# Moving the last column block of the adjacency transpose from TensorE to a blocked load and a VectorE transpose, with paired adjacency reloads

A Trainium2 kernel in raw Bass, reviewed for correctness before it was run.

## The reference

~~~python
import numpy as np
import jax
import jax.numpy as jnp
def _softmax(x, axis=-1):
    return jax.nn.softmax(x, axis=axis)
def _gelu(x):
    return jax.nn.gelu(x, approximate=True)
def _silu(x):
    return jax.nn.silu(x)
def _sigmoid(x):
    return jax.nn.sigmoid(x)
def _layernorm(x, axis=-1, eps=1e-05):
    m = jnp.mean(x, axis=axis, keepdims=True)
    v = jnp.var(x, axis=axis, keepdims=True)
    return (x - m) / jnp.sqrt(v + eps)
def _scatter_add(tgt, idx, src, axis=0):
    return tgt.at[idx].add(src)
def _segment_sum(src, seg, n):
    return jax.ops.segment_sum(src, seg, n)
kernel_name = 'mk_adj_preln_d1_adj_r2_6c73da'
def setup_inputs(seed: int=0):
    np.random.seed(seed)
    _w = jnp.asarray
    def _rec_inputs():
        import jax
        import jax.numpy as jnp
        _gk = jax.random.key(seed)
        x = -0.0005207 + 1.001 * jax.random.normal(jax.random.fold_in(_gk, 1), (16, 512, 128), jnp.float32)
        _a = jax.random.bernoulli(jax.random.fold_in(_gk, 2), 0.03125, (16, 512, 512))
        _a = jnp.logical_or(_a, jnp.swapaxes(_a, -1, -2))
        _a = jnp.logical_or(_a, jnp.eye(512, dtype=bool))
        _af = _a.astype(jnp.float32)
        _af = _af * jax.random.uniform(jax.random.fold_in(_gk, 3), (16, 512, 512), jnp.float32, 0.05, 1)
        adj = _af
        return (x, adj)
    x, adj = _rec_inputs()
    def _L0_gnn_setup():
        import jax, jax.numpy as jnp
        import numpy as np
        B, N, F = (8, 512, 128)
        OUT, REL = (128, 16)
        NADJ = 7
        key = jax.random.key(seed)
        k0, k1, k2, k3, k4 = jax.random.split(key, 5)
        features = jax.random.normal(k0, (B, N, F), dtype=jnp.float32)
        A1 = jax.random.uniform(k1, (B, N, N), dtype=jnp.float32)
        A2 = jax.random.uniform(k2, (B, N, N), dtype=jnp.float32)
        W = jax.random.normal(k3, (NADJ, F + REL, OUT), dtype=jnp.float32) * 0.05
        W_edges = jnp.ones((NADJ, REL), dtype=jnp.float32)
        b = jax.random.uniform(k4, (N, OUT), dtype=jnp.float32, minval=-0.05, maxval=0.05)
        return {'features': features, 'A1': A1, 'A2': A2, 'W': W, 'W_edges': W_edges, 'b': b}
    _L0_gnn_all = _L0_gnn_setup()
    _L0_gnn_in = {k: v for k, v in _L0_gnn_all.items() if k in ('W', 'W_edges', 'b')}
    del _L0_gnn_all
    return {'x': x, 'adj': adj, 'L0_gnn_W': _L0_gnn_in['W'], 'L0_gnn_W_edges': _L0_gnn_in['W_edges'], 'L0_gnn_b': _L0_gnn_in['b']}
def reference(x, adj, L0_gnn_W, L0_gnn_W_edges, L0_gnn_b):
    import jax
    import jax.numpy as jnp
    def _L0_gnn_ref(features, A1, A2, W, W_edges, b):
        import jax, jax.numpy as jnp
        import numpy as np
        B, N, F = (8, 512, 128)
        OUT, REL = (128, 16)
        NADJ = 7
        eye = jnp.zeros_like(A1) + jnp.eye(N, dtype=A1.dtype)
        shifted = jnp.roll(eye, 1, axis=0)
        A_fwd = [A1, A2, shifted]
        A_list = A_fwd + [jnp.swapaxes(a, 1, 2) for a in A_fwd]
        A_list.append(eye)
        A = jnp.stack(A_list, axis=0)
        HW = jnp.einsum('bnf,rfo->rbno', features, W[:, :F]) + jnp.einsum('rd,rdo->ro', W_edges, W[:, F:])[:, None, None, :]
        AHW = jnp.einsum('rbnm,rbmo->rbno', A, HW)
        out = jnp.max(AHW, axis=0) + b
        return out
    h = jnp.maximum(_layernorm(x, axis=-1), 0.0)
    x = x + _L0_gnn_ref(h, adj, adj, L0_gnn_W, L0_gnn_W_edges, L0_gnn_b)
    return x
_drawn_inputs = setup_inputs
def setup_inputs(seed=0):
    import zlib
    import numpy as np
    out = dict(_drawn_inputs(seed))
    spreads = {'L0_gnn_W_edges': (1.0, 0.2)}
    factors = {'L0_gnn_b': 8.0}
    for name, (base, spread) in spreads.items():
        noise = np.random.default_rng([zlib.crc32(name.encode()), seed]).standard_normal(out[name].shape)
        drawn = base * np.exp(spread * noise) if base else spread * noise
        out[name] = jnp.asarray(drawn.astype(out[name].dtype))
    for name, factor in factors.items():
        out[name] = (out[name] * factor).astype(out[name].dtype)
    return out
~~~

## The kernel before

This version passed the check below.

~~~python
from contextlib import ExitStack
import concourse.bass as bass
from concourse import mybir
def gnn_layer(nc, x, adj, W, W_edges, bias, out):
    fp32 = mybir.dt.float32
    fp32r = mybir.dt.float32r
    ALU = mybir.AluOpType
    ACT = mybir.ActivationFunctionType
    B, N, F = x.shape
    R, FE, O = W.shape
    REL = FE - F
    P = 128
    C = N // P
    EPS = 1e-5
    W_DVE = R // 2
    WARM = 8
    FWD, BWD, EYE = (0, 1), (3, 4), (2, 5, 6)
    ORDER = (*EYE, *FWD, *BWD)
    BANK = {EYE[0]: 0, EYE[1]: 1, FWD[0]: 2, FWD[1]: 0, BWD[0]: 2, BWD[1]: 0, EYE[2]: 1}
    SUMS_BANK = 1
    S = 2 * C
    Q = 32
    G = P // Q
    PAIRS = B // 2
    HALF = N // 2
    ctx = ExitStack()
    with ctx:
        def sb(name, shape, dt=fp32):
            return ctx.enter_context(nc.sbuf_tensor(name, shape, dt))
        def bank(name):
            return ctx.enter_context(nc.psum_tensor(name, [P, N], fp32))
        def sem(name):
            return ctx.enter_context(nc.semaphore(name))
        def pair(make, name, *args):
            return [make(f"{name}{q}", *args) for q in range(2)]
        ident = sb("ident", [P, P])
        minus_half, eps, minus_one = (sb(s, [P, C]) for s in ("minus_half", "eps", "minus_one"))
        w_sb = sb("w_sb", [P, R, O])
        w_hi = sb("w_hi", [P, R, O], fp32r)
        w_lo = sb("w_lo", [P, R, O], fp32r)
        we_sb = sb("we_sb", [R * REL, O])
        wedge = sb("wedge", [R * REL, 1])
        own_relation = sb("own_relation", [R * REL, R])
        wedge_cols = sb("wedge_cols", [R * REL, R])
        c_col = sb("c_col", [P, R])
        bias_sb = sb("bias_sb", [P, N])
        warm = sb("warm", [P, N], fp32r)
        a_sb = pair(sb, "a_sb", [P, C, N])
        a_hi = pair(sb, "a_hi", [P, C, N], fp32r)
        a_lo = pair(sb, "a_lo", [P, C, N], fp32r)
        at_hi = pair(sb, "at_hi", [P, C, N], fp32r)
        at_lo = pair(sb, "at_lo", [P, C, N], fp32r)
        x_sb = pair(sb, "x_sb", [P, C, F])
        xp_sb = sb("xp_sb", [P, N])
        xb_sb = pair(sb, "xb_sb", [P, N])
        h_sb = pair(sb, "h_sb", [P, C, F])
        h_hi = pair(sb, "h_hi", [P, C, F], fp32r)
        h_lo = pair(sb, "h_lo", [P, C, F], fp32r)
        ht_hi = pair(sb, "ht_hi", [P, N], fp32r)
        ht_lo = pair(sb, "ht_lo", [P, N], fp32r)
        stats = pair(sb, "stats", [P, C, 6])
        mean_var = pair(sb, "mean_var", [P, C, 2])
        var_eps = pair(sb, "var_eps", [P, C])
        neg_mean = pair(sb, "neg_mean", [P, C])
        rstd = pair(sb, "rstd", [P, C])
        shift = pair(sb, "shift", [P, C])
        sums = pair(sb, "sums", [P, 2, C])
        sum_rows = pair(sb, "sum_rows", [S, P])
        sum_all = pair(sb, "sum_all", [P, 2, N])
        fwd_hi = sb("fwd_hi", [P, N], fp32r)
        fwd_lo = sb("fwd_lo", [P, N], fp32r)
        bwd_hi = sb("bwd_hi", [P, N], fp32r)
        bwd_lo = sb("bwd_lo", [P, N], fp32r)
        best = pair(sb, "best", [P, N])
        turned = pair(sb, "turned", [P, N])
        o_sb = pair(sb, "o_sb", [P, N])
        at_ps = pair(bank, "at_ps")
        turn_ps = bank("turn_ps")
        fwd_ps = bank("fwd_ps")
        bwd_ps = bank("bwd_ps")
        rel_ps = [bank(f"rel_ps{i}") for i in range(3)]
        sums_dram = [nc.dram_tensor(f"sums_dram{q}", [S, P], fp32, kind="Internal").ap() for q in range(2)]
        def at_bank(b, i):
            return rel_ps[i] if isinstance(b, int) and b == 0 and i < 2 else at_ps[i % 2]
        w_loaded, we_loaded, wedge_loaded, bias_loaded = (
            sem(s) for s in ("w_loaded", "we_loaded", "wedge_loaded", "bias_loaded"))
        a_loaded = [[sem(f"a_loaded{q}_{j}") for j in range(C)] for q in range(2)]
        x_loaded, xp_loaded = pair(sem, "x_loaded"), sem("xp_loaded")
        out_stored = pair(sem, "out_stored")
        sums_stored, sums_spread = pair(sem, "sums_stored"), pair(sem, "sums_spread")
        ident_zeroed, ident_ready, consts_ready = sem("ident_zeroed"), sem("ident_ready"), sem("consts_ready")
        warm_zeroed = sem("warm_zeroed")
        own_relation_ready, wedge_cols_ready = sem("own_relation_ready"), sem("wedge_cols_ready")
        h0_ready, h0_hi_ready, h0_lo_ready = sem("h0_ready"), sem("h0_hi_ready"), sem("h0_lo_ready")
        c_multiplied, c_ready = sem("c_multiplied"), sem("c_ready")
        w_hi_ready, w_lo_ready = sem("w_hi_ready"), sem("w_lo_ready")
        bn_done, mean_var_ready, ve_ready, rstd_ready, shift_ready = (
            sem(s) for s in ("bn_done", "mean_var_ready", "ve_ready", "rstd_ready", "shift_ready"))
        h_ready, h_hi_ready, h_lo_ready = sem("h_ready"), sem("h_hi_ready"), sem("h_lo_ready")
        h_turned, ht_hi_ready, ht_lo_ready = sem("h_turned"), sem("ht_hi_ready"), sem("ht_lo_ready")
        a_hi_ready = [sem(f"a_hi_ready{j}") for j in range(C)]
        a_lo_ready = [sem(f"a_lo_ready{j}") for j in range(C)]
        a_turned = [sem(f"a_turned{i}") for i in range(C)]
        at_hi_ready = [sem(f"at_hi_ready{i}") for i in range(C)]
        at_lo_ready = [sem(f"at_lo_ready{i}") for i in range(C)]
        sums_turned, sum_rows_ready = sem("sums_turned"), sem("sum_rows_ready")
        xb_ready = sem("xb_ready")
        fwd_done, fwd_hi_ready, fwd_lo_ready = sem("fwd_done"), sem("fwd_hi_ready"), sem("fwd_lo_ready")
        bwd_done, bwd_hi_ready, bwd_lo_ready = sem("bwd_done"), sem("bwd_hi_ready"), sem("bwd_lo_ready")
        filled = {r: sem(f"filled{r}") for r in (*FWD, *BWD)}
        rel_done = [sem(f"rel_done{r}") for r in range(R)]
        joined = [sem(f"joined{r}") for r in range(R)]
        best_turned, out_ready = sem("best_turned"), sem("out_ready")
        half_filled, half_done, half_joined, half_stored = (
            sem(s) for s in ("half_filled", "half_done", "half_joined", "half_stored"))
        half_turned, half_out_ready = pair(sem, "half_turned"), pair(sem, "half_out_ready")
        def wait(eng, semaphore, count):
            if not isinstance(count, int) or count > 0:
                eng.wait_ge(semaphore, count)
        def after(k, q):
            return (k, 1) if q == 0 else (k + 1, 0)
        def before(k, q):
            return (k, 0) if q == 1 else (k - 1, 1)
        def is_batch(b, n):
            return isinstance(b, int) and b == n
        def rel_bank(b, r):
            return rel_ps[2] if isinstance(b, int) and b == 0 and r == EYE[1] else rel_ps[BANK[r]]
        def later_batches(eng, step):
            step(0, 1, 2)
            with eng.Fori(1, PAIRS - 1) as k:
                step(k, 0, 2)
                step(k, 1, 2)
            step(PAIRS - 1, 0, 1)
            step(PAIRS - 1, 1, 0)
        def by_blocks(nodes):
            return nodes.rearrange("(c n) (g f) -> g n c f", n=Q, f=Q)
        def store_half(queue, half, blocks):
            cols = slice(half * HALF, (half + 1) * HALF)
            queue.wait_ge(half_out_ready[half], 1)
            for g in blocks:
                queue.dma_start(by_blocks(out[B - 1, cols, :])[g],
                                o_sb[1][g * Q:(g + 1) * Q, cols].rearrange("n (c f) -> n c f", f=Q)
                                ).then_inc(half_stored, 16)
        block = ctx.enter_context(nc.Block())
        @block.sync
        def _(sp):
            def load_x(k, q):
                sp.dma_start(x_sb[q][:], x[2 * k + q, :, :].rearrange("(j p) f -> p j f", p=P)).then_inc(x_loaded[q], 16)
            def load_by_blocks(to, nodes, loaded):
                for g in range(G):
                    sp.dma_start(to[g * Q:(g + 1) * Q, :].rearrange("n (c f) -> n c f", f=Q),
                                 by_blocks(nodes)[g]).then_inc(loaded, 16)
            def store_by_blocks(nodes, held, stored):
                for g in range(G):
                    sp.dma_start(by_blocks(nodes)[g],
                                 held[g * Q:(g + 1) * Q, :].rearrange("n (c f) -> n c f", f=Q)).then_inc(stored, 16)
            def load_a(k, q, j):
                sp.dma_start(a_sb[q][:, j, :], adj[2 * k + q, j * P:(j + 1) * P, :]).then_inc(a_loaded[q][j], 16)
            def reload_x(k, q):
                sp.wait_ge(h_ready, 2 * k + q + 1)
                load_x(k + 1, q)
            def load_xp(k, q):
                wait(sp, xb_ready, 2 * k + q)
                load_by_blocks(xp_sb, x[2 * k + q, :, :], xp_loaded)
            def reload_a(k, q):
                b = 2 * k + q
                sp.wait_ge(a_turned[C - 1], b + 1)
                for j in range(C):
                    sp.wait_ge(a_lo_ready[j], b + 1)
                    load_a(k + 1, q, j)
            def spread_sums(k, q):
                b = 2 * k + q
                sp.wait_ge(sum_rows_ready, b + 1)
                sp.dma_start(sums_dram[q][:, :], sum_rows[q][:]).then_inc(sums_stored[q], 16)
                if is_batch(b, 0):
                    load_by_blocks(bias_sb, bias, bias_loaded)
                sp.wait_ge(sums_stored[q], 16 * (k + 1))
                sp.dma_start(sum_all[q][:].rearrange("p t n -> p (t n)"),
                             sums_dram[q].rearrange("s p -> (s p)").unsqueeze(0).to_broadcast([P, 2 * N])
                             ).then_inc(sums_spread[q], 16)
            def store(k, q):
                sp.wait_ge(out_ready, 2 * k + q + 1)
                store_by_blocks(out[2 * k + q, :, :], o_sb[q], out_stored[q])
            def step(k, q, more, stored=True):
                sums_first = is_batch(2 * k + q, 0) or is_batch(2 * k + q, B - 1)
                if sums_first:
                    spread_sums(k, q)
                if more:
                    reload_x(k, q)
                    reload_a(k, q)
                if stored:
                    store(k - 1, q)
                if not sums_first:
                    spread_sums(k, q)
                load_xp(k, q)
            load_x(0, 0)
            for j in range(C):
                load_a(0, 0, j)
            sp.wait_ge(a_loaded[0][0], 16)
            load_x(0, 1)
            sp.dma_start(w_sb[:], W[:, 0:F, :].rearrange("r f o -> f r o")).then_inc(w_loaded, 16)
            for j in range(C):
                load_a(0, 1, j)
            sp.dma_start(we_sb[:], W[:, F:FE, :]).then_inc(we_loaded, 16)
            with nc.allow_non_contiguous_dma(reason="a few hundred bytes, once"):
                sp.dma_start(wedge[:], W_edges.rearrange("r (d one) -> (r d) one", one=1)).then_inc(wedge_loaded, 16)
            step(0, 0, True, stored=False)
            step(0, 1, True, stored=False)
            with sp.Fori(1, PAIRS - 1) as k:
                step(k, 0, True)
                step(k, 1, True)
            step(PAIRS - 1, 0, False)
            step(PAIRS - 1, 1, False)
            store(PAIRS - 1, 0)
            for half in range(2):
                store_half(sp, half, range(0, G // 2))
            sp.wait_ge(out_stored[0], G * 16 * PAIRS)
            sp.wait_ge(out_stored[1], G * 16 * (PAIRS - 1))
            sp.wait_ge(half_stored, 2 * G * 16)
        @block.gpsimd
        def _(pool):
            def reciprocal_std(k, q):
                b = 2 * k + q
                pool.wait_ge(mean_var_ready, b + 1)
                wait(pool, h_ready, b - 1)
                pool.tensor_tensor(var_eps[q][:], mean_var[q][:, :, 1], eps[:], ALU.add)
                pool.tensor_tensor(neg_mean[q][:], mean_var[q][:, :, 0], minus_one[:], ALU.mult).then_inc(ve_ready, 1)
                pool.wait_ge(ve_ready, b + 1)
                pool.tensor_tensor(rstd[q][:], var_eps[q][:], minus_half[:], ALU.pow).then_inc(rstd_ready, 1)
                pool.wait_ge(rstd_ready, b + 1)
                pool.tensor_tensor(shift[q][:], neg_mean[q][:], rstd[q][:], ALU.mult).then_inc(shift_ready, 1)
            def split_a(k, q, j):
                b = 2 * k + q
                pool.wait_ge(a_hi_ready[j], b + 1)
                wait(pool, bwd_done, b - 1)
                pool.tensor_tensor(a_lo[q][:, j, :], a_sb[q][:, j, :], a_hi[q][:, j, :].bitcast(fp32),
                                   ALU.subtract).then_inc(a_lo_ready[j], 1)
            def split_h(k, q):
                b = 2 * k + q
                pool.wait_ge(h_hi_ready, b + 1)
                wait(pool, fwd_done, b - 1)
                wait(pool, bwd_done, b - 1)
                pool.tensor_tensor(h_lo[q][:], h_sb[q][:], h_hi[q][:].bitcast(fp32),
                                   ALU.subtract).then_inc(h_lo_ready, 1)
            def add_bias(k, q):
                b = 2 * k + q
                pool.wait_ge(xp_loaded, G * 16 * (b + 1))
                wait(pool, out_ready, b - 1)
                pool.tensor_tensor(xb_sb[q][:], xp_sb[:], bias_sb[:], ALU.add).then_inc(xb_ready, 1)
            def finish(k, q):
                b = 2 * k + q
                pool.wait_ge(best_turned, b + 1)
                pool.wait_ge(xb_ready, b + 1)
                wait(pool, out_stored[q], G * 16 * k)
                pool.tensor_tensor(o_sb[q][:], turned[q][:], xb_sb[q][:], ALU.add).then_inc(out_ready, 1)
            def first_step():
                ahead = (0, 1)
                split_a(0, 0, 2)
                split_a(0, 0, 3)
                reciprocal_std(*ahead)
                pool.wait_ge(w_hi_ready, 1)
                pool.tensor_tensor(w_lo[:, W_DVE:, :], w_sb[:, W_DVE:, :], w_hi[:, W_DVE:, :].bitcast(fp32),
                                   ALU.subtract).then_inc(w_lo_ready, 1)
            def step(k, q, left):
                if is_batch(2 * k + q, 1):
                    split_a(k, q, 0)
                    reciprocal_std(*after(k, q))
                    split_a(k, q, 1)
                    split_a(k, q, 2)
                    split_a(k, q, 3)
                    pool.wait_ge(bias_loaded, G * 16)
                else:
                    if left:
                        reciprocal_std(*after(k, q))
                    split_a(k, q, 2)
                    split_a(k, q, 3)
                    finish(k - 1, q)
                add_bias(*before(k, q))
                if left:
                    ahead = after(k, q)
                    split_h(*ahead)
                    split_a(*ahead, 0)
                    split_a(*ahead, 1)
            pool.memset(ident[:], 0.0).then_inc(ident_zeroed, 1)
            pool.memset(minus_half[:], -0.5)
            pool.memset(eps[:], EPS)
            pool.memset(minus_one[:], -1.0).then_inc(consts_ready, 1)
            pool.wait_ge(ident_zeroed, 1)
            pool.affine_select(out=ident[:], in_=ident[:], compare_op=ALU.not_equal, fill=1.0, base=0,
                               pattern=[[-1, P]], channel_multiplier=1).then_inc(ident_ready, 1)
            pool.wait_ge(consts_ready, 1)
            pool.wait_ge(ve_ready, 1)
            pool.tensor_tensor(rstd[0][:], var_eps[0][:], minus_half[:], ALU.pow).then_inc(rstd_ready, 1)
            first_step()
            later_batches(pool, step)
            add_bias(PAIRS - 1, 1)
            finish(PAIRS - 1, 0)
            pool.wait_ge(half_turned[0], 1)
            pool.wait_ge(xb_ready, B)
            pool.wait_ge(out_stored[1], G * 16 * (PAIRS - 1))
            pool.tensor_tensor(o_sb[1][:, 0:HALF], turned[1][:, 0:HALF], xb_sb[1][:, 0:HALF],
                               ALU.add).then_inc(half_out_ready[0], 1)
        @block.scalar
        def _(act):
            def round_a(k, q, j):
                b = 2 * k + q
                act.wait_ge(a_loaded[q][j], 16 * (k + 1))
                wait(act, bwd_done, b - 1)
                wait(act, sums_turned, b - 1)
                act.activation(a_hi[q][:, j, :], a_sb[q][:, j, :], ACT.Copy,
                               accum_out=sums[q][:, 0, j:j + 1]).then_inc(a_hi_ready[j], 1)
            def round_at(k, q, i):
                b = 2 * k + q
                act.wait_ge(a_turned[i], b + 1)
                wait(act, fwd_done, b - 1)
                wait(act, sums_turned, b - 1)
                act.activation(at_hi[q][:, i, :], at_bank(b, i)[:], ACT.Copy,
                               accum_out=sums[q][:, 1, i:i + 1]).then_inc(at_hi_ready[i], 1)
            def normalise(k, q):
                b = 2 * k + q
                act.wait_ge(x_loaded[q], 16 * (k + 1))
                act.wait_ge(shift_ready, b + 1)
                wait(act, h_lo_ready, b - 1)
                wait(act, h_turned, b - 1)
                for j in range(C):
                    last = act.activation(h_sb[q][:, j, :], x_sb[q][:, j, :], ACT.Relu,
                                          bias=shift[q][:, j:j + 1], scale=rstd[q][:, j:j + 1])
                last.then_inc(h_ready, 1)
            def round_ht(k, q):
                b = 2 * k + q
                act.wait_ge(h_turned, b + 1)
                wait(act, rel_done[EYE[-1]], b - 1)
                act.activation(ht_hi[q][:], turn_ps[:], ACT.Copy).then_inc(ht_hi_ready, 1)
            def round_fwd(k, q):
                b = 2 * k + q
                act.wait_ge(fwd_done, b + 1)
                wait(act, rel_done[FWD[-1]], b)
                act.activation(fwd_hi[:], fwd_ps[:], ACT.Copy).then_inc(fwd_hi_ready, 1)
            def round_bwd(k, q):
                b = 2 * k + q
                act.wait_ge(bwd_done, b + 1)
                wait(act, rel_done[BWD[-1]], b)
                act.activation(bwd_hi[:], bwd_ps[:], ACT.Copy).then_inc(bwd_hi_ready, 1)
            def take_sums(k, q, turned_ps=rel_ps[SUMS_BANK]):
                act.wait_ge(sums_turned, 2 * k + q + 1)
                wait(act, sums_stored[q], 16 * k)
                act.activation(sum_rows[q][:], turned_ps[0:S, 0:P], ACT.Copy).then_inc(sum_rows_ready, 1)
            def fill(k, q, r, to, after_it, cols=slice(0, N)):
                act.wait_ge(sums_spread[q], 16 * (k + 1))
                act.activation(to[:, cols], sum_all[q][:, 0 if r in FWD else 1, cols], ACT.Copy,
                               scale=c_col[:, r:r + 1]).then_inc(after_it, 1)
            def join_first(k, q):
                b = 2 * k + q
                r = ORDER[0]
                act.wait_ge(rel_done[r], b + 1)
                wait(act, best_turned, b - 1)
                act.activation(best[q][:], rel_bank(b, r)[:], ACT.Identity,
                               bias=c_col[:, r:r + 1]).then_inc(joined[r], 1)
            def first_step():
                ahead = (0, 1)
                act.wait_ge(w_loaded, 16)
                act.activation(w_hi[:], w_sb[:], ACT.Copy).then_inc(w_hi_ready, 1)
                take_sums(0, 0)
                round_at(*ahead, 0)
                round_at(*ahead, 1)
                normalise(*ahead)
                act.wait_ge(c_ready, 1)
                join_first(0, 0)
                round_fwd(0, 0)
                round_ht(*ahead)
                round_at(*ahead, 2)
                round_at(*ahead, 3)
                round_a(*ahead, 0)
                round_a(*ahead, 1)
            def step(k, q, left):
                b = 2 * k + q
                prev = before(k, q)
                second = is_batch(b, 1)
                if not second:
                    round_at(k, q, 2)
                    round_at(k, q, 3)
                if not left:
                    take_sums(k, q, at_ps[0])
                join_first(k, q)
                if second:
                    act.wait_ge(joined[EYE[1]], b)
                else:
                    act.wait_ge(joined[BWD[0]], b - 1)
                fill(*prev, FWD[0], rel_ps[BANK[FWD[0]]], filled[FWD[0]])
                if second:
                    round_a(k, q, 2)
                act.wait_ge(joined[EYE[0]], b + 1)
                fill(*prev, FWD[1], rel_ps[BANK[FWD[1]]], filled[FWD[1]])
                if second:
                    round_a(k, q, 3)
                    round_bwd(*prev)
                if left:
                    ahead = after(k, q)
                    normalise(*ahead)
                act.wait_ge(joined[FWD[0]], b)
                fill(*prev, BWD[0], rel_ps[BANK[BWD[0]]], filled[BWD[0]])
                if left:
                    round_at(*ahead, 0)
                    take_sums(k, q)
                else:
                    round_fwd(k, q)
                act.wait_ge(joined[FWD[1]], b)
                fill(*prev, BWD[1], rel_ps[BANK[BWD[1]]], filled[BWD[1]])
                if left:
                    round_at(*ahead, 1)
                    round_ht(*ahead)
                    round_fwd(k, q)
                    for j in range(C):
                        round_a(*ahead, j)
                    round_bwd(k, q)
            act.wait_ge(consts_ready, 1)
            act.activation(neg_mean[1][:], minus_one[:], ACT.Copy)
            def normalise_chunk(j):
                act.activation(h_sb[0][:, j, :], x_sb[0][:, j, :], ACT.Relu, bias=shift[0][:, j:j + 1],
                               scale=rstd[0][:, j:j + 1]).then_inc(h_ready if j == C - 1 else h0_ready, 1)
            round_a(0, 0, 0)
            round_a(0, 0, 1)
            act.wait_ge(x_loaded[0], 16)
            act.wait_ge(shift_ready, 1)
            for j in range(C):
                normalise_chunk(j)
            round_a(0, 0, 2)
            round_a(0, 0, 3)
            for i in range(C):
                round_at(0, 0, i)
            round_ht(0, 0)
            first_step()
            later_batches(act, step)
            k, q = PAIRS - 1, 1
            act.wait_ge(joined[BWD[0]], B - 1)
            fill(k, q, FWD[0], rel_ps[BANK[FWD[0]]], filled[FWD[0]])
            act.wait_ge(joined[BWD[1]], B - 1)
            fill(k, q, FWD[1], rel_ps[BANK[FWD[1]]], filled[FWD[1]])
            act.wait_ge(fwd_lo_ready, B)
            fill(k, q, BWD[0], fwd_ps, filled[BWD[0]])
            round_bwd(k, q)
            act.wait_ge(joined[EYE[2]], B)
            fill(k, q, BWD[1], rel_ps[BANK[EYE[2]]], half_filled, slice(0, HALF))
            act.wait_ge(bwd_lo_ready, B)
            fill(k, q, BWD[1], bwd_ps, filled[BWD[1]], slice(HALF, N))
            for half in range(2):
                store_half(act, half, range(G // 2, G))
        @block.vector
        def _(dve):
            def moments(k, q):
                dve.wait_ge(x_loaded[q], 16 * (k + 1))
                for j in range(C):
                    last = dve.bn_stats(stats[q][:, j, :], x_sb[q][:, j, :])
                last.then_inc(bn_done, 1)
            def mean_and_variance(q):
                for j in range(C):
                    last = dve.bn_aggr(mean_var[q][:, j, :], stats[q][:, j, :])
                last.then_inc(mean_var_ready, 1)
            def round_h(k, q):
                b = 2 * k + q
                dve.wait_ge(h_ready, b + 1)
                wait(dve, fwd_done, b - 1)
                wait(dve, bwd_done, b - 1)
                dve.tensor_copy(h_hi[q][:], h_sb[q][:]).then_inc(h_hi_ready, 1)
            def split_at(k, q, i):
                b = 2 * k + q
                dve.wait_ge(at_hi_ready[i], b + 1)
                wait(dve, fwd_done, b - 1)
                dve.tensor_tensor(at_lo[q][:, i, :], at_bank(b, i)[:], at_hi[q][:, i, :].bitcast(fp32),
                                  ALU.subtract).then_inc(at_lo_ready[i], 1)
            def split_ht(k, q):
                b = 2 * k + q
                dve.wait_ge(ht_hi_ready, b + 1)
                wait(dve, rel_done[EYE[-1]], b - 1)
                dve.tensor_tensor(ht_lo[q][:], turn_ps[:], ht_hi[q][:].bitcast(fp32),
                                  ALU.subtract).then_inc(ht_lo_ready, 1)
            def split_fwd(k, q):
                dve.wait_ge(fwd_hi_ready, 2 * k + q + 1)
                dve.tensor_tensor(fwd_lo[:], fwd_ps[:], fwd_hi[:].bitcast(fp32),
                                  ALU.subtract).then_inc(fwd_lo_ready, 1)
            def split_bwd(k, q):
                dve.wait_ge(bwd_hi_ready, 2 * k + q + 1)
                dve.tensor_tensor(bwd_lo[:], bwd_ps[:], bwd_hi[:].bitcast(fp32),
                                  ALU.subtract).then_inc(bwd_lo_ready, 1)
            def join(k, q, r, held=None):
                b = 2 * k + q
                held = rel_bank(b, r) if held is None else held
                dve.wait_ge(rel_done[r], b + 1)
                dve.wait_ge(joined[ORDER[ORDER.index(r) - 1]], b + 1)
                if r in EYE:
                    dve.scalar_tensor_tensor(out=best[q][:], in0=held[:], scalar=c_col[:, r:r + 1],
                                             in1=best[q][:], op0=ALU.add, op1=ALU.max).then_inc(joined[r], 1)
                else:
                    dve.tensor_tensor(best[q][:], held[:], best[q][:], ALU.max).then_inc(joined[r], 1)
            def turn_best(k, q):
                b = 2 * k + q
                dve.wait_ge(joined[ORDER[-1]], b + 1)
                wait(dve, out_ready, b - 1)
                dve.transpose(turned[q][:], best[q][:]).then_inc(best_turned, 1)
            def first_step():
                ahead = (0, 1)
                dve.wait_ge(w_hi_ready, 1)
                dve.tensor_tensor(w_lo[:, :W_DVE, :], w_sb[:, :W_DVE, :], w_hi[:, :W_DVE, :].bitcast(fp32),
                                  ALU.subtract).then_inc(w_lo_ready, 1)
                dve.wait_ge(own_relation_ready, 1)
                dve.wait_ge(wedge_loaded, 16)
                dve.tensor_tensor(wedge_cols[:], wedge[:].to_broadcast([R * REL, R]), own_relation[:],
                                  ALU.mult).then_inc(wedge_cols_ready, 1)
                split_at(*ahead, 0)
                split_at(*ahead, 1)
                dve.wait_ge(c_multiplied, 1)
                dve.tensor_copy(c_col[:], rel_ps[0][:, 0:R]).then_inc(c_ready, 1)
                round_h(*ahead)
                dve.wait_ge(h_hi_ready, 2)
                dve.tensor_tensor(h_lo[1][:], h_sb[1][:], h_hi[1][:].bitcast(fp32),
                                  ALU.subtract).then_inc(h_lo_ready, 1)
                split_fwd(0, 0)
                split_ht(*ahead)
                split_at(*ahead, 2)
                join(0, 0, EYE[1])
                join(0, 0, EYE[2])
                moments(1, 0)
                dve.wait_ge(bn_done, 3)
                mean_and_variance(0)
                split_at(*ahead, 3)
            def step(k, q, left):
                b = 2 * k + q
                prev = before(k, q)
                if not is_batch(b, 1):
                    split_at(k, q, 2)
                    split_at(k, q, 3)
                split_bwd(*prev)
                join(k, q, EYE[1])
                join(*prev, FWD[0])
                if left:
                    ahead = after(k, q)
                    round_h(*ahead)
                join(*prev, FWD[1])
                if left:
                    split_at(*ahead, 0)
                else:
                    split_fwd(k, q)
                if left > 1:
                    moments(k + 1, q)
                join(*prev, BWD[0])
                if left > 1:
                    dve.wait_ge(bn_done, b + 3)
                if left:
                    split_at(*ahead, 1)
                if left > 1:
                    mean_and_variance(q)
                if left:
                    split_fwd(k, q)
                join(*prev, BWD[1])
                if left:
                    split_ht(*ahead)
                else:
                    turn_best(*prev)
                join(k, q, EYE[2])
                if left:
                    turn_best(*prev)
            dve.memset(warm[:].bitcast(fp32), 0.0).then_inc(warm_zeroed, 1)
            dve.wait_ge(ident_ready, 1)
            dve.tensor_reduce(own_relation[:], ident[0:R * REL, 0:R * REL].rearrange("p (r d) -> p r d", d=REL),
                              mybir.AxisListType.X, ALU.add).then_inc(own_relation_ready, 1)
            moments(0, 0)
            dve.wait_ge(bn_done, 1)
            mean_and_variance(0)
            dve.wait_ge(mean_var_ready, 1)
            dve.wait_ge(consts_ready, 1)
            dve.tensor_tensor(var_eps[0][:], mean_var[0][:, :, 1], eps[:], ALU.add).then_inc(ve_ready, 1)
            def split_a(j):
                dve.wait_ge(a_hi_ready[j], 1)
                dve.tensor_tensor(a_lo[0][:, j, :], a_sb[0][:, j, :], a_hi[0][:, j, :].bitcast(fp32),
                                  ALU.subtract).then_inc(a_lo_ready[j], 1)
            def round_h_chunk(j):
                last = j == C - 1
                dve.wait_ge(h_ready if last else h0_ready, 1 if last else j + 1)
                dve.tensor_copy(h_hi[0][:, j, :], h_sb[0][:, j, :]).then_inc(h_hi_ready if last else h0_hi_ready, 1)
            def split_h_chunk(j):
                last = j == C - 1
                dve.wait_ge(h_hi_ready if last else h0_hi_ready, 1 if last else j + 1)
                dve.tensor_tensor(h_lo[0][:, j, :], h_sb[0][:, j, :], h_hi[0][:, j, :].bitcast(fp32),
                                  ALU.subtract).then_inc(h_lo_ready if last else h0_lo_ready, 1)
            split_a(0)
            dve.wait_ge(rstd_ready, 1)
            dve.scalar_tensor_tensor(out=shift[0][:], in0=mean_var[0][:, :, 0], scalar=-1.0, in1=rstd[0][:],
                                     op0=ALU.mult, op1=ALU.mult).then_inc(shift_ready, 1)
            split_a(1)
            for j in range(C):
                round_h_chunk(j)
                split_h_chunk(j)
            moments(0, 1)
            dve.wait_ge(bn_done, 2)
            mean_and_variance(1)
            for i in range(C):
                split_at(0, 0, i)
            split_ht(0, 0)
            first_step()
            later_batches(dve, step)
            k, q = PAIRS - 1, 1
            split_bwd(k, q)
            join(k, q, FWD[0])
            join(k, q, FWD[1])
            join(k, q, BWD[0], fwd_ps)
            dve.wait_ge(joined[BWD[0]], B)
            dve.wait_ge(out_ready, B - 2)
            for half, (held, done, count) in enumerate(((rel_ps[BANK[EYE[2]]], half_done, 1),
                                                        (bwd_ps, rel_done[BWD[1]], B))):
                cols = slice(half * HALF, (half + 1) * HALF)
                dve.wait_ge(done, count)
                dve.tensor_tensor(best[q][:, cols], held[:, cols], best[q][:, cols], ALU.max).then_inc(half_joined, 1)
                dve.wait_ge(half_joined, half + 1)
                dve.transpose(turned[q][:, cols], best[q][:, cols]).then_inc(half_turned[half], 1)
            cols = slice(HALF, N)
            dve.wait_ge(half_turned[1], 1)
            dve.wait_ge(xb_ready, B)
            dve.wait_ge(out_stored[1], G * 16 * (PAIRS - 1))
            dve.tensor_tensor(o_sb[q][:, cols], turned[q][:, cols], xb_sb[q][:, cols], ALU.add).then_inc(half_out_ready[1], 1)
        @block.tensor
        def _(pe):
            def turn_a(k, q, i):
                b = 2 * k + q
                if i == 0:
                    for j in range(C):
                        pe.wait_ge(a_loaded[q][j], 16 * (k + 1))
                if i >= 2:
                    pe.wait_ge(at_lo_ready[i - 2], b + 1)
                else:
                    pe.wait_ge(at_lo_ready[i + 2], b)
                for j in range(C):
                    last = pe.transpose(at_bank(b, i)[:, j * P:(j + 1) * P], a_sb[q][:, j, i * P:(i + 1) * P], ident[:])
                last.then_inc(a_turned[i], 1)
            def turn_h(k, q):
                b = 2 * k + q
                pe.wait_ge(h_ready, b + 1)
                wait(pe, ht_lo_ready, b)
                for j in range(C):
                    last = pe.transpose(turn_ps[:, j * P:(j + 1) * P], h_sb[q][:, j, :], ident[:])
                last.then_inc(h_turned, 1)
            def turn_sums(k, q, to=rel_ps[SUMS_BANK]):
                b = 2 * k + q
                pe.wait_ge(a_hi_ready[C - 1], b + 1)
                pe.wait_ge(at_hi_ready[C - 1], b + 1)
                if is_batch(b, 0):
                    pe.wait_ge(at_lo_ready[1], 1)
                pe.transpose(to[0:S, 0:P], sums[q][:].rearrange("p t c -> p (t c)"), ident[:]).then_inc(sums_turned, 1)
            def passes(out, w_hi_, w_lo_, m_hi, m_lo, start, stop, onto=False):
                pe.matmul(out, w_hi_, m_hi, start=start, stop=False, skip_group_check=onto)
                pe.matmul(out, w_hi_, m_lo, start=False, stop=False, skip_group_check=onto)
                return pe.matmul(out, w_lo_, m_hi, start=False, stop=stop, skip_group_check=onto)
            def bwd(k, q, j):
                b = 2 * k + q
                if isinstance(b, int) and b == 0 and j < C - 1:
                    pe.wait_ge(h0_hi_ready, j + 1)
                    pe.wait_ge(h0_lo_ready, j + 1)
                elif j == 0 or (isinstance(b, int) and b == 0):
                    pe.wait_ge(h_hi_ready, b + 1)
                    pe.wait_ge(h_lo_ready, b + 1)
                if j == 0:
                    wait(pe, bwd_lo_ready, b)
                pe.wait_ge(a_hi_ready[j], b + 1)
                pe.wait_ge(a_lo_ready[j], b + 1)
                last = passes(bwd_ps[:], h_hi[q][:, j, :], h_lo[q][:, j, :], a_hi[q][:, j, :], a_lo[q][:, j, :],
                              j == 0, j == C - 1)
                if j == C - 1:
                    last.then_inc(bwd_done, 1)
            def fwd(k, q, i):
                b = 2 * k + q
                if i == 0:
                    pe.wait_ge(h_hi_ready, b + 1)
                    pe.wait_ge(h_lo_ready, b + 1)
                    wait(pe, fwd_lo_ready, b)
                pe.wait_ge(at_hi_ready[i], b + 1)
                pe.wait_ge(at_lo_ready[i], b + 1)
                last = passes(fwd_ps[:], h_hi[q][:, i, :], h_lo[q][:, i, :], at_hi[q][:, i, :], at_lo[q][:, i, :],
                              i == 0, i == C - 1)
                if i == C - 1:
                    last.then_inc(fwd_done, 1)
            def eye(k, q, r):
                b = 2 * k + q
                if r == EYE[0]:
                    pe.wait_ge(ht_hi_ready, b + 1)
                    pe.wait_ge(ht_lo_ready, b + 1)
                    if is_batch(b, 1):
                        pe.wait_ge(joined[EYE[0]], 1)
                    else:
                        wait(pe, joined[BWD[1]], b - 1)
                elif r == EYE[1]:
                    wait(pe, joined[EYE[2]], b)
                else:
                    pe.wait_ge(sum_rows_ready, b + 1)
                    if not (isinstance(b, int) and b == 0):
                        pe.wait_ge(joined[EYE[1]], b + 1)
                passes(rel_bank(b, r)[:], w_hi[:, r, :], w_lo[:, r, :], ht_hi[q][:], ht_lo[q][:],
                       True, True).then_inc(rel_done[r], 1)
            def along(k, q, r, to=None):
                b = 2 * k + q
                to = rel_ps[BANK[r]] if to is None else to
                pe.wait_ge(filled[r], b + 1)
                if r in FWD:
                    hi, lo = fwd_hi, fwd_lo
                    pe.wait_ge(fwd_hi_ready, b + 1)
                    pe.wait_ge(fwd_lo_ready, b + 1)
                else:
                    hi, lo = bwd_hi, bwd_lo
                    pe.wait_ge(bwd_hi_ready, b + 1)
                    pe.wait_ge(bwd_lo_ready, b + 1)
                passes(to[:], w_hi[:, r, :], w_lo[:, r, :], hi[:], lo[:], False, True, onto=True).then_inc(rel_done[r], 1)
            def first_step():
                ahead = (0, 1)
                bwd(0, 0, 0)
                bwd(0, 0, 1)
                turn_h(0, 0)
                bwd(0, 0, 2)
                fwd(0, 0, 0)
                bwd(0, 0, 3)
                turn_sums(0, 0)
                turn_a(*ahead, 0)
                fwd(0, 0, 1)
                fwd(0, 0, 2)
                turn_a(*ahead, 1)
                fwd(0, 0, 3)
                pe.wait_ge(we_loaded, 16)
                pe.wait_ge(wedge_cols_ready, 1)
                pe.matmul(rel_ps[0][:, 0:R], we_sb[:], wedge_cols[:], start=True, stop=True).then_inc(c_multiplied, 1)
                pe.wait_ge(w_hi_ready, 1)
                pe.wait_ge(w_lo_ready, 2)
                pe.wait_ge(c_ready, 1)
                eye(0, 0, EYE[0])
                eye(0, 0, EYE[1])
                turn_h(*ahead)
                eye(0, 0, EYE[2])
                turn_a(*ahead, 2)
                turn_a(*ahead, 3)
            def step(k, q, left):
                b = 2 * k + q
                ahead, prev = after(k, q), before(k, q)
                fwd(k, q, 0)
                eye(k, q, EYE[0])
                fwd(k, q, 1)
                if not left:
                    pe.wait_ge(at_lo_ready[2], B)
                    turn_sums(k, q, at_ps[0])
                eye(k, q, EYE[1])
                fwd(k, q, 2)
                along(*prev, FWD[0])
                fwd(k, q, 3)
                along(*prev, FWD[1])
                if left:
                    turn_a(*ahead, 0)
                    turn_a(*ahead, 1)
                    turn_h(*ahead)
                    pe.wait_ge(joined[EYE[1]], b + 1)
                    turn_sums(k, q)
                bwd(k, q, 0)
                along(*prev, BWD[0])
                bwd(k, q, 1)
                along(*prev, BWD[1])
                bwd(k, q, 2)
                eye(k, q, EYE[2])
                bwd(k, q, 3)
                if left:
                    turn_a(*ahead, 2)
                    turn_a(*ahead, 3)
            pe.wait_ge(warm_zeroed, 1)
            for _ in range(WARM):
                pe.matmul(rel_ps[2][:], warm[:, 0:P], warm[:], start=True, stop=True)
            pe.wait_ge(ident_ready, 1)
            for j in range(C):
                pe.wait_ge(a_loaded[0][j], 16)
                for i in range(C):
                    last = pe.transpose(at_bank(0, i)[:, j * P:(j + 1) * P], a_sb[0][:, j, i * P:(i + 1) * P], ident[:])
                    if j == C - 1:
                        last.then_inc(a_turned[i], 1)
            first_step()
            later_batches(pe, step)
            k, q = PAIRS - 1, 1
            along(k, q, FWD[0])
            along(k, q, FWD[1])
            along(k, q, BWD[0], fwd_ps)
            r = BWD[1]
            for half, (to, ready, count, done) in enumerate(((rel_ps[BANK[EYE[2]]], half_filled, 1, half_done),
                                                             (bwd_ps, filled[r], B, rel_done[r]))):
                cols = slice(half * HALF, (half + 1) * HALF)
                pe.wait_ge(ready, count)
                passes(to[:, cols], w_hi[:, r, :], w_lo[:, r, :], bwd_hi[:, cols], bwd_lo[:, cols],
                       False, True, onto=True).then_inc(done, 1)
_INS = ["x", "adj", "L0_gnn_W", "L0_gnn_W_edges", "L0_gnn_b"]
def kernel(**inputs):
    import numpy as np
    import concourse.bacc as bacc
    from concourse import mybir
    from concourse.bass_utils import run_bass_kernel_spmd
    nc = bacc.Bacc("TRN2", target_bir_lowering=False, num_devices=1)
    arrays, args = {}, []
    for name in _INS:
        a = np.ascontiguousarray(inputs[name])
        arrays[f"in_{name}"] = a
        args.append(nc.dram_tensor(f"in_{name}", a.shape, mybir.dt.from_np(a.dtype), kind="ExternalInput").ap())
    out = nc.dram_tensor("out", inputs["x"].shape, mybir.dt.float32, kind="ExternalOutput").ap()
    gnn_layer(nc, *args, out)
    r = run_bass_kernel_spmd(nc, [arrays], core_ids=[0])
    return r.results[0]["out"]
~~~

## The change

The change takes one of the four 128-column blocks of each transposed adjacency matrix off TensorE and PSUM. The sync queue loads that block in 32×32 pieces into `a_blocks`, and VectorE transposes it in place of the PE into `at_last`, which the rounding and splitting steps then read from SBUF. Block 1 no longer shares its PSUM bank with that block, which relaxes its wait. The reloads of `a_sb` are also merged into two DMAs of two row blocks each.

~~~diff
--- before.py
+++ after.py
@@ -47,8 +47,10 @@
         warm = sb("warm", [P, N], fp32r)
         a_sb = pair(sb, "a_sb", [P, C, N])
         a_hi = pair(sb, "a_hi", [P, C, N], fp32r)
         a_lo = pair(sb, "a_lo", [P, C, N], fp32r)
+        a_blocks = sb("a_blocks", [P, N])
+        at_last = sb("at_last", [P, N])
         at_hi = pair(sb, "at_hi", [P, C, N], fp32r)
         at_lo = pair(sb, "at_lo", [P, C, N], fp32r)
         x_sb = pair(sb, "x_sb", [P, C, F])
         xp_sb = sb("xp_sb", [P, N])
@@ -79,14 +81,17 @@
         fwd_ps = bank("fwd_ps")
         bwd_ps = bank("bwd_ps")
         rel_ps = [bank(f"rel_ps{i}") for i in range(3)]
         sums_dram = [nc.dram_tensor(f"sums_dram{q}", [S, P], fp32, kind="Internal").ap() for q in range(2)]
-        def at_bank(b, i):
+        def at_from(b, i):
+            if i == C - 1:
+                return at_last
             return rel_ps[i] if isinstance(b, int) and b == 0 and i < 2 else at_ps[i % 2]
         w_loaded, we_loaded, wedge_loaded, bias_loaded = (
             sem(s) for s in ("w_loaded", "we_loaded", "wedge_loaded", "bias_loaded"))
         a_loaded = [[sem(f"a_loaded{q}_{j}") for j in range(C)] for q in range(2)]
         x_loaded, xp_loaded = pair(sem, "x_loaded"), sem("xp_loaded")
+        a_blocks_loaded = sem("a_blocks_loaded")
         out_stored = pair(sem, "out_stored")
         sums_stored, sums_spread = pair(sem, "sums_stored"), pair(sem, "sums_spread")
         ident_zeroed, ident_ready, consts_ready = sem("ident_zeroed"), sem("ident_ready"), sem("consts_ready")
         warm_zeroed = sem("warm_zeroed")
@@ -163,12 +168,19 @@
                 wait(sp, xb_ready, 2 * k + q)
                 load_by_blocks(xp_sb, x[2 * k + q, :, :], xp_loaded)
             def reload_a(k, q):
                 b = 2 * k + q
-                sp.wait_ge(a_turned[C - 1], b + 1)
-                for j in range(C):
-                    sp.wait_ge(a_lo_ready[j], b + 1)
-                    load_a(k + 1, q, j)
+                sp.wait_ge(a_turned[C - 2], b + 1)
+                for first in range(0, C, 2):
+                    sp.wait_ge(a_lo_ready[first], b + 1)
+                    sp.wait_ge(a_lo_ready[first + 1], b + 1)
+                    sp.dma_start(a_sb[q][:, first:first + 2, :],
+                                 adj[2 * k + 2 + q, first * P:(first + 2) * P, :].rearrange("(j p) m -> p j m", p=P)
+                                 ).then_inc(a_loaded[q][first + 1], 16)
+            def load_a_blocks(k, q):
+                b = 2 * k + q
+                wait(sp, a_turned[C - 1], b)
+                load_by_blocks(a_blocks, adj[b, :, (C - 1) * P:], a_blocks_loaded)
             def spread_sums(k, q):
                 b = 2 * k + q
                 sp.wait_ge(sum_rows_ready, b + 1)
                 sp.dma_start(sums_dram[q][:, :], sum_rows[q][:]).then_inc(sums_stored[q], 16)
@@ -192,16 +204,20 @@
                     store(k - 1, q)
                 if not sums_first:
                     spread_sums(k, q)
                 load_xp(k, q)
+                if more:
+                    load_a_blocks(k + 1, q)
             load_x(0, 0)
             for j in range(C):
                 load_a(0, 0, j)
+            load_a_blocks(0, 0)
             sp.wait_ge(a_loaded[0][0], 16)
             load_x(0, 1)
             sp.dma_start(w_sb[:], W[:, 0:F, :].rearrange("r f o -> f r o")).then_inc(w_loaded, 16)
             for j in range(C):
                 load_a(0, 1, j)
+            load_a_blocks(0, 1)
             sp.dma_start(we_sb[:], W[:, F:FE, :]).then_inc(we_loaded, 16)
             with nc.allow_non_contiguous_dma(reason="a few hundred bytes, once"):
                 sp.dma_start(wedge[:], W_edges.rearrange("r (d one) -> (r d) one", one=1)).then_inc(wedge_loaded, 16)
             step(0, 0, True, stored=False)
@@ -303,9 +319,9 @@
         @block.scalar
         def _(act):
             def round_a(k, q, j):
                 b = 2 * k + q
-                act.wait_ge(a_loaded[q][j], 16 * (k + 1))
+                act.wait_ge(a_loaded[q][j if isinstance(k, int) and k == 0 else j // 2 * 2 + 1], 16 * (k + 1))
                 wait(act, bwd_done, b - 1)
                 wait(act, sums_turned, b - 1)
                 act.activation(a_hi[q][:, j, :], a_sb[q][:, j, :], ACT.Copy,
                                accum_out=sums[q][:, 0, j:j + 1]).then_inc(a_hi_ready[j], 1)
@@ -313,9 +329,9 @@
                 b = 2 * k + q
                 act.wait_ge(a_turned[i], b + 1)
                 wait(act, fwd_done, b - 1)
                 wait(act, sums_turned, b - 1)
-                act.activation(at_hi[q][:, i, :], at_bank(b, i)[:], ACT.Copy,
+                act.activation(at_hi[q][:, i, :], at_from(b, i)[:], ACT.Copy,
                                accum_out=sums[q][:, 1, i:i + 1]).then_inc(at_hi_ready[i], 1)
             def normalise(k, q):
                 b = 2 * k + q
                 act.wait_ge(x_loaded[q], 16 * (k + 1))
@@ -455,8 +471,13 @@
             def mean_and_variance(q):
                 for j in range(C):
                     last = dve.bn_aggr(mean_var[q][:, j, :], stats[q][:, j, :])
                 last.then_inc(mean_var_ready, 1)
+            def turn_a_blocks(k, q):
+                b = 2 * k + q
+                dve.wait_ge(a_blocks_loaded, G * 16 * (b + 1))
+                wait(dve, at_hi_ready[C - 1], b)
+                dve.transpose(at_last[:], a_blocks[:]).then_inc(a_turned[C - 1], 1)
             def round_h(k, q):
                 b = 2 * k + q
                 dve.wait_ge(h_ready, b + 1)
                 wait(dve, fwd_done, b - 1)
@@ -465,9 +486,9 @@
             def split_at(k, q, i):
                 b = 2 * k + q
                 dve.wait_ge(at_hi_ready[i], b + 1)
                 wait(dve, fwd_done, b - 1)
-                dve.tensor_tensor(at_lo[q][:, i, :], at_bank(b, i)[:], at_hi[q][:, i, :].bitcast(fp32),
+                dve.tensor_tensor(at_lo[q][:, i, :], at_from(b, i)[:], at_hi[q][:, i, :].bitcast(fp32),
                                   ALU.subtract).then_inc(at_lo_ready[i], 1)
             def split_ht(k, q):
                 b = 2 * k + q
                 dve.wait_ge(ht_hi_ready, b + 1)
@@ -513,8 +534,9 @@
                 round_h(*ahead)
                 dve.wait_ge(h_hi_ready, 2)
                 dve.tensor_tensor(h_lo[1][:], h_sb[1][:], h_hi[1][:].bitcast(fp32),
                                   ALU.subtract).then_inc(h_lo_ready, 1)
+                turn_a_blocks(*ahead)
                 split_fwd(0, 0)
                 split_ht(*ahead)
                 split_at(*ahead, 2)
                 join(0, 0, EYE[1])
@@ -534,8 +556,9 @@
                 join(*prev, FWD[0])
                 if left:
                     ahead = after(k, q)
                     round_h(*ahead)
+                    turn_a_blocks(*ahead)
                 join(*prev, FWD[1])
                 if left:
                     split_at(*ahead, 0)
                 else:
@@ -589,8 +612,9 @@
             split_a(1)
             for j in range(C):
                 round_h_chunk(j)
                 split_h_chunk(j)
+            turn_a_blocks(0, 0)
             moments(0, 1)
             dve.wait_ge(bn_done, 2)
             mean_and_variance(1)
             for i in range(C):
@@ -621,16 +645,20 @@
         def _(pe):
             def turn_a(k, q, i):
                 b = 2 * k + q
                 if i == 0:
-                    for j in range(C):
+                    for j in range(C) if isinstance(k, int) and k == 0 else (1, 3):
                         pe.wait_ge(a_loaded[q][j], 16 * (k + 1))
-                if i >= 2:
-                    pe.wait_ge(at_lo_ready[i - 2], b + 1)
+                if i == 2:
+                    pe.wait_ge(at_lo_ready[0], b + 1)
+                elif i == 0:
+                    pe.wait_ge(at_lo_ready[2], b)
+                elif is_batch(b, 1):
+                    pe.wait_ge(at_lo_ready[1], b)
                 else:
-                    pe.wait_ge(at_lo_ready[i + 2], b)
+                    wait(pe, at_lo_ready[1], b)
                 for j in range(C):
-                    last = pe.transpose(at_bank(b, i)[:, j * P:(j + 1) * P], a_sb[q][:, j, i * P:(i + 1) * P], ident[:])
+                    last = pe.transpose(at_from(b, i)[:, j * P:(j + 1) * P], a_sb[q][:, j, i * P:(i + 1) * P], ident[:])
                 last.then_inc(a_turned[i], 1)
             def turn_h(k, q):
                 b = 2 * k + q
                 pe.wait_ge(h_ready, b + 1)
@@ -731,9 +759,8 @@
                 eye(0, 0, EYE[1])
                 turn_h(*ahead)
                 eye(0, 0, EYE[2])
                 turn_a(*ahead, 2)
-                turn_a(*ahead, 3)
             def step(k, q, left):
                 b = 2 * k + q
                 ahead, prev = after(k, q), before(k, q)
                 fwd(k, q, 0)
@@ -761,17 +788,16 @@
                 eye(k, q, EYE[2])
                 bwd(k, q, 3)
                 if left:
                     turn_a(*ahead, 2)
-                    turn_a(*ahead, 3)
             pe.wait_ge(warm_zeroed, 1)
             for _ in range(WARM):
                 pe.matmul(rel_ps[2][:], warm[:, 0:P], warm[:], start=True, stop=True)
             pe.wait_ge(ident_ready, 1)
             for j in range(C):
                 pe.wait_ge(a_loaded[0][j], 16)
-                for i in range(C):
-                    last = pe.transpose(at_bank(0, i)[:, j * P:(j + 1) * P], a_sb[0][:, j, i * P:(i + 1) * P], ident[:])
+                for i in range(C - 1):
+                    last = pe.transpose(at_from(0, i)[:, j * P:(j + 1) * P], a_sb[0][:, j, i * P:(i + 1) * P], ident[:])
                     if j == C - 1:
                         last.then_inc(a_turned[i], 1)
             first_step()
             later_batches(pe, step)
~~~

## The check

The check is the build for the chip, then a run in the instruction-level simulator with its race detector on. The run must end, and the outputs must be finite and agree with the reference within bounds. The ways it can end:

A. it passes
B. a data race: two accesses to the same memory (SBUF, PSUM or DRAM) that nothing orders, a PSUM bank conflict among them
C. a semaphore race: a wait that different increments can meet, or an increment or clear that is not ordered with a wait and can change what the wait sees
D. deadlock or hang: instructions wait on each other for ever, whether the build finds the cycle, the simulator stops, or the run times out
E. NaN or inf turns up in an output or on the way
F. wrong values: finite, but they differ from the reference by more than the check allows
G. a read of memory that was never written or still holds another tile's data, or an access out of bounds
H. the build refuses the kernel: no space, an operand or instruction that the hardware rules do not allow, or a check of the builder such as low-precision accumulation
I. the chip stops the program with an error

## The review, before the run

**Layout.** `load_by_blocks` puts A[32c+n, 384+32g+f] at `a_blocks[32g+n, 32c+f]`. The VectorE transpose works on 32×32 blocks (the Trainium skill, "VectorE: DVE Perf Modes"), so `at_last[32g+f, 32c+n]` receives that element. That is `at_last[p, n] = A[n, 384+p]`, the value the PE produced. The fp32 `[128, 512]` form is already used for `turned`. No numerics change.

**`a_blocks`.** One buffer, written by four DMAs of +16. The reader waits `G * 16 * (b + 1)`. The next load waits `wait(sp, a_turned[C - 1], b)`, so two loads are never in flight together and no increment is ambiguous. Loads: two in the prologue, then `more` steps for batches 2 to 15, 16 in all. Transposes: batch 0 in the prologue, batch 1 in `first_step`, then 14 steps with `left`, also 16.

**`at_last`.** Written by DVE, then read by ACT after `a_turned[3] >= b+1`. DVE's `split_at` reads it after `at_hi_ready[3]`, which covers the read after write. The overwrite waits `at_hi_ready[C - 1] >= b`, so ACT's read is closed. DVE's own read in `split_at(b-1, 3)` is not closed by that wait; `at_lo_ready[3]` would have closed it. From batch 2 on, no other chain covers it: PE's `along(FWD[0])` precedes `fwd(.., 3)`. Only DVE program order remains, with `split_bwd`, two joins and `round_h` between. This is write after read on a strict FIFO engine, not the stale read-after-write case, so it should hold. Elsewhere `add_bias` and the `FWD[1]` fill do wait on their own engine, so this place deserves the least trust.

**PSUM.** `at_ps[0]` alternates between blocks 0 and 2. Block 2 waits `at_lo_ready[0] >= b+1`; the next block 0 waits `at_lo_ready[2] >= b`. `at_ps[1]` holds only block 1 and waits `at_lo_ready[1] >= b`. The two branches for batch 1 and later do the same thing. Batch 0 still uses `rel_ps[0]` and `rel_ps[1]`, released by the unchanged `fwd` and `turn_sums` waits. The last step's sums in `at_ps[0]` wait `at_lo_ready[2] >= B`. No bank loses an ordering.

**`a_sb` reload.** PE's last read is now block 2, so `a_turned[C - 2] >= b+1` is enough. Both `a_lo_ready` values of each pair are awaited, and each follows ACT's read. Semaphores `a_loaded[q][1]` and `[3]` receive 16 per trip, so they stand at 16·(k+1). `round_a` uses index j for k = 0 and `j // 2 * 2 + 1` afterwards; `turn_a` uses all four, then `(1, 3)`. Symbolic k is always at least 1. Counts agree.

**Deadlock.** SP blocks in `load_a_blocks(0, 1)` until batch 0 is transposed. DVE reaches that transpose needing only x, adjacency and block loads issued earlier. The `wedge` and `we_sb` loads behind that block are awaited only after this transpose. At the end of SP step b, SP waits for the transpose of b+1, which DVE does in step b. That needs x, adjacency, blocks and sums that SP issued by step b-1. In `first_step`, ACT's `round_at(0, 1, 3)` needs the batch 1 transpose, placed before `split_fwd`, and ACT owes nothing later to it. No cycle found.

**Space and operands.** Two extra 2 KiB rows per partition bring the total to about 160 KiB of the roughly 208 KiB usable. One semaphore is added. The DMA's last dimension is contiguous (32 fp32), the same pattern as `xp_sb`. The `split_at` inputs both start at partition 0. All four uses of the renamed `at_bank` were changed.

**Uninitialised reads.** `a_blocks` and `at_last` are fully written before every read.

Chances: A 0.71, B 0.17, C 0.02, D 0.04, E 0.01, F 0.02, G 0.01, H 0.02, I 0.00.

Forecast: A.

## The result

The version failed with a data race.

~~~text
RaceCondition: Single-core race (core 0)
WRITE(at_last) without proper synchronization with prior op READ(at_last) which is DVE instruction #58, but this WRITE is only synchronized with DVE instructions through #57.
Prior Instruction I-1094 : DVE TensorTensor wait:S[at_hi_ready3]>=2 out=[dt.float32r@at_lo1_set+1536:[[2048, 128], [1, 512]]] in=[dt.float32@at_last_set:[[512, 128], [1, 512]], dt.float32@at_hi1_set+1536:[[2048, 128], [1, 512]]] op=AluOpType.subtract  update:S[at_lo_ready3]++1
Current Instruction I-1109 : DVE StreamTranspose wait:S[at_hi_ready3]>=2 out=[dt.float32@at_last_set:[[512, 128], [1, 512]]] in=[dt.float32@a_blocks_set:[[512, 128], [1, 512]]]  update:S[a_turned3]++1
~~~

## The repair

A later version passed the same check. Against the failing version:

~~~diff
--- before.py
+++ after.py
@@ -475,7 +475,7 @@
             def turn_a_blocks(k, q):
                 b = 2 * k + q
                 dve.wait_ge(a_blocks_loaded, G * 16 * (b + 1))
-                wait(dve, at_hi_ready[C - 1], b)
+                wait(dve, at_lo_ready[C - 1], b)
                 dve.transpose(at_last[:], a_blocks[:]).then_inc(a_turned[C - 1], 1)
             def round_h(k, q):
                 b = 2 * k + q
@@ -652,10 +652,8 @@
                     pe.wait_ge(at_lo_ready[0], b + 1)
                 elif i == 0:
                     pe.wait_ge(at_lo_ready[2], b)
-                elif is_batch(b, 1):
+                else:
                     pe.wait_ge(at_lo_ready[1], b)
-                else:
-                    wait(pe, at_lo_ready[1], b)
                 for j in range(C):
                     last = pe.transpose(at_from(b, i)[:, j * P:(j + 1) * P], a_sb[q][:, j, i * P:(i + 1) * P], ident[:])
                 last.then_inc(a_turned[i], 1)
~~~

## Which parts matter

Each of these was run through the same check:

- only the part of the repair at lines 478 to 478 (from `wait(dve, at_hi_ready[C - 1], b)`) of the failing version: passed the check
- only the part of the repair at lines 655 to 658 (from `elif is_batch(b, 1):`) of the failing version: failed with a data race, as before

## Why

`at_last` has one writer and two readers in each batch. DVE writes it in `turn_a_blocks`. ACT reads it in `round_at(.., 3)` and increments `at_hi_ready[3]`. DVE then reads it in `split_at(.., 3)`, which waits for that increment and itself increments `at_lo_ready[3]`. The last reader is therefore the subtraction on DVE.

The overwrite waits only for the first reader:

`wait(dve, at_hi_ready[C - 1], b)`

For batch b this shows that ACT has finished batch b-1. It says nothing about the DVE subtraction of batch b-1, which starts after the same increment.

The tool's pair can be placed by counting. The printed read waits `at_hi_ready3` >= 2, which is `b + 1` for batch 1, and its output is `at_lo1`. It is `split_at(*ahead, 3)` at the end of DVE's `first_step`. The printed write waits `at_hi_ready3` >= 2, which is `b` for batch 2. It is `turn_a_blocks(1, 0)`, reached from `step(0, 1, 2)`.

Counting DVE's data instructions from the memset of `warm` gives 36 before `first_step`. In `first_step`, `turn_a_blocks(*ahead)` is the 44th, `mean_and_variance(0)` is the 54th to 57th, and `split_at(*ahead, 3)` is the 58th. That matches "DVE instruction #58".

The count also explains "only synchronized with DVE instructions through #57". The last `bn_aggr` raises `mean_var_ready` to 3. Pool's `reciprocal_std(1, 0)` waits for that and leads to `shift_ready`. ACT's `normalise(1, 0)` waits for `shift_ready` and raises `h_ready` to 3. DVE's `round_h(1, 0)` waits for `h_ready` just before the transpose. DVE thus learns through other engines that #57 is complete, and nothing tells it about #58.

Only PE's `fwd(k, q, 3)` waits for `at_lo_ready[3]`. In PE's `step` it comes after `along(*prev, FWD[0])`, so the join that precedes the transpose on DVE carries no news of it. Before the change, `turn_a` for block 1 waited on `at_lo_ready[i + 2]`, which is this same semaphore. The edit removed that wait along with the shared bank. Kept as it was, it would not have ordered this transpose, because in PE's `step` it comes after `along(*prev, FWD[1])`.

Batch 1 is not reported because it is covered. The read by `split_at(0, 0, 3)` is awaited by PE's `fwd(0, 0, 3)`. The matmul that increments `c_multiplied` follows it on PE, and DVE waits for `c_multiplied` before `turn_a_blocks(*ahead)`.

The repair line is `wait(dve, at_lo_ready[C - 1], b)`. Batches 0 to b-1 raise this semaphore to exactly b, so the transpose starts only after the last subtraction has completed. ACT's read stays covered, because each subtraction first waits for `at_hi_ready[3]`. This is a cure: it adds the missing order and moves no data. Run alone, this line passed.

The rewrite of the `elif is_batch(b, 1)` branches has nothing to do with the fault. `turn_a` is called only for batches from 1 on, where `wait` always emits the wait, so the old and new code do the same. Run alone, it still failed with a data race.

The message names this one pair. That later trips raced in the same way follows from the code and was not run separately.

## On a chip

Harm on a chip looks unlikely, though nothing shown measures this case. The Trainium skill, "VectorE: DVE Perf Modes", reports stale data for back-to-back reads after writes on DVE without a semaphore, and says one intervening DVE operation removes it. Here the hazard is a write after a read, and the code places four DVE instructions between the two: `split_bwd`, two joins and `round_h`.

## The review in hindsight

The review found the exact place and called it the one that deserves the least trust. It wrote that DVE's own read "is not closed by that wait; `at_lo_ready[3]` would have closed it", and that "From batch 2 on, no other chain covers it". Both statements are right, yet it gave B only 0.17 and chose A.

The step that went wrong is "This is write after read on a strict FIFO engine, not the stale read-after-write case, so it should hold." That argues about what the engine would probably do. The check includes a race detector, and the question was whether a semaphore chain orders the two accesses. The review had already answered that with no.

The code offered a further sign, which the review itself cited: "`add_bias` and the `FWD[1]` fill do wait on their own engine". The `FWD[1]` fill waits on `joined[EYE[0]]`, which ACT itself increments after its read of the same bank. A version that had passed this check thus paid for a same-engine wait before a write after a read. The new code left that wait out.

The remark that the two `turn_a` branches do the same thing was right, and the part run agrees with it.

## What to carry to other kernels

When a buffer is used again, list every reader and check that a semaphore chain or an explicit drain orders each of them before the overwrite, even a reader that runs on the engine that overwrites the buffer. This race detector did not accept program order on one engine as ordering, with four instructions in between. When an edit drops a wait because its old purpose is gone, check whether a buffer that the edit adds needs the same semaphore before its own reuse. If a review finds a pair of conflicting compute instructions, not both on TensorE, that no semaphore chain, drain or barrier orders, it should forecast a race for a check of this kind.
